# A change to a kernel

A Trainium2 kernel in raw Bass. Each change is traced through the code before it is run; then its result is given, and at the end why.

## The inputs

From the reference program:

~~~python
kernel_name = 'mk_gnn_resnorm_d4_gnn_r64_70d48a'
~~~

The reference program's inputs, by name, type and shape:

~~~text
x: float32 [50000, 128]
src: int32 [25000]
dst: int32 [25000]
edge_type_1344: int32 [25000]
edge_type_9: int32 [25000]
edge_weight1: float32 [25000, 1]
L0_gnn_basis: float32 [4, 128, 128]
L0_gnn_comp: float32 [1344, 4]
L0_gnn_bias: float32 [128]
L0_gnn_gamma: float32 [128]
L0_gnn_beta: float32 [128]
L1_gnn_W_neigh: float32 [128, 128]
L1_gnn_W_self: float32 [128, 128]
L1_gnn_b: float32 [128]
L2_gnn_W_msg: float32 [128, 128]
L2_gnn_b_msg: float32 [128]
L2_gnn_edge_embed: float32 [9, 128]
L2_gnn_W_ih: float32 [384, 128]
L2_gnn_W_hh: float32 [384, 128]
L2_gnn_b_ih: float32 [384]
L2_gnn_b_hh: float32 [384]
L3_gnn_W_lin: float32 [128, 128]
L3_gnn_b_lin: float32 [128]
L3_gnn_W_gate: float32 [1, 128]
L3_gnn_b_gate: float32 [1]
L3_gnn_W_out: float32 [128, 128]
L3_gnn_b_out: float32 [128]
~~~

## The kernel

This version passes the check below. Parts that the changes do not touch are left out, as marked.

~~~python
import struct
from contextlib import ExitStack
import concourse.bass as bass
from concourse import mybir
F32 = mybir.dt.float32
BF16 = mybir.dt.bfloat16
I32 = mybir.dt.int32
U16 = mybir.dt.uint16
ALU = mybir.AluOpType
ACT = mybir.ActivationFunctionType
P = 128
N = 50000
E = 25000
D = 128
EPS = 1e-5
TYPES = 9
RELS, BASES = 1344, 4
G = 8
BLOCK = P * G
BLOCKS = -(-N // BLOCK)
NPAD = BLOCKS * BLOCK
TILES = BLOCKS * G
HALVES = TILES // 4
TAIL = (N - (BLOCKS - 1) * BLOCK) // G
LAST = NPAD - 1
ECOLS = -(-E // P)
ELAST = E - (P - 1) * ECOLS
ETILES = ECOLS
MTILES = -(-2 * E // P)
MCOLS = 392
SCOLS = 256
DST, SRC, REV = 0, 1, 2
SHIFT_D = 512
CENTRE, SHIFT_S = 25088, 256
RING = 28
SET = RING // 2
LAG = 6
# ... lines 38 to 44 stand in the diff
PAD_S = float_of((LAST - CENTRE + SHIFT_S) << 16)
def runs(count):
    whole = count // 16 * 16
    return [(a, b) for a, b in ((0, whole), (whole, count)) if b > a]
class Half:
    def __init__(self, i, u):
        self.i, self.u = i, u
# ... lines 52 to 54 left out
    def minus(self, lag):
        return Half(self.i + (self.u - lag) // 4, (self.u - lag) % 4)
    def live(self):
        return not isinstance(self.i, int) or 0 <= self.k < HALVES
    def landed(self):
        return self.i * 16 + 16
def each_half(eng, stage, lag):
    peeled = -(-(lag + 4) // 4)
    for k in range(4 * peeled):
        stage(Half(k // 4, k % 4))
    with eng.Fori(peeled, HALVES // 4) as i:
        for u in range(4):
            stage(Half(i, u))
    for k in range(HALVES // 4 * 4, HALVES + lag):
        stage(Half(k // 4, k % 4))
def wait(eng, sem, value):
    if not isinstance(value, int) or value > 0:
        eng.wait_ge(sem, value)
def build(nc, x_in, src_in, dst_in, rel_in, type_in, weight_in, basis_in, comp_in, bias0_in, gamma_in,
          beta_in, wneigh_in, wself_in, b1_in, wmsg_in, bmsg_in, emb_in, wih_in, whh_in, bih_in, bhh_in,
          wlin_in, blin_in, wgate_in, bgate_in, wout_in, bout_in, out):
    with ExitStack() as ctx:
        def sb(name, shape, dt=F32):
            return ctx.enter_context(nc.sbuf_tensor(name, shape, dt))
        def sem(name):
            return ctx.enter_context(nc.semaphore(name))
        x1_rows = nc.dram_tensor("x1_rows", [NPAD, D], F32).ap()
# ... lines 82 to 85 left out
        wide = [ctx.enter_context(nc.psum_tensor(f"wide{n}", [P, 4, 256], F32)) for n in range(2)]
        bank = [ctx.enter_context(nc.psum_tensor(f"bank{n}", [P, 512], F32)) for n in range(4)]
        ident = sb("ident", [P, P])
        ones = sb("ones", [P, P])
        iota = sb("iota", [P, BLOCK])
        block_base = sb("block_base", [P, 64])
        eps_col = sb("eps_col", [P, 1])
        key_dst = sb("key_dst", [P, ETILES])
        key_src = sb("key_src", [P, ETILES])
        key_all = sb("key_all", [P, MCOLS])
        at_edge = sb("at_edge", [P, ETILES], I32)
# ... lines 97 to 105 stand in the diff
        basis = sb("basis", [P, BASES * D])
        column = sb("column", [P, 16])
        xb = sb("xb", [P, 4, 4 * D])
# ... lines 109 to 117 stand in the diff
        inverse = sb("inverse", [P, 4, 4])
        offset = sb("offset", [P, 4, 4])
        big = sb("big", [P, ETILES * MSG])
        messages = big[:, :].rearrange("p (e f) -> p e f", f=MSG)
        def part(offset, *shape):
            size = 1
            for n in shape:
                size *= n
            piece = big[:, offset:offset + size]
            if len(shape) == 2:
                piece = piece.rearrange("p (a b) -> p a b", a=shape[0])
            if len(shape) == 3:
                piece = piece.rearrange("p (a b c) -> p a b c", a=shape[0], b=shape[1])
            return piece, offset + size
        landed = [sem(f"landed{j}") for j in range(FLIGHT)]
        raw_rel, at = part(0, ECOLS)
        raw_src, at = part(at, ECOLS)
        raw_dst, at = part(at, ECOLS)
        raw_type, at = part(at, ECOLS)
        weight, at = part(at, ECOLS)
        coef, at = part(at, ECOLS, BASES)
        payload_out, at = part(at, ECOLS, 8)
        keys0, at = part(at, 3 * SCOLS)
        keys1, at = part(at, 3 * SCOLS)
        position, at = part(at, 3 * SCOLS)
        gray, at = part(at, 3 * SCOLS)
        flips, at = part(at, 3 * SCOLS)
        edge_no, at = part(at, ECOLS)
        place, at = part(at, 2, ECOLS)
        scratch, at = part(at, 4, MCOLS)
        table_dst, at = part(at, SCOLS)
        table_src, at = part(at, SCOLS)
        table_all, at = part(at, 2 * SCOLS)
        last_keys, at = part(at, 8)
# ... lines 152 to 157 stand in the diff
        keys = [keys0, keys1]
        def ints(piece):
            return piece.bitcast(I32)
# ... lines 161 to 163 left out
        vector_chain = sem("vector_chain")
# ... lines 165 to 169 left out
        compared = sem("compared")
# ... lines 171 to 177 left out
        for m in range(1, 17):
            first = DST if m < 16 else SRC
# ... lines 180 to 187 left out
                steps.append(("flip", m, DST))
        steps.append(("turn", None, SRC))
# ... lines 190 to 196 stand in the diff
                for j in range(RING):
                    first = isinstance(i, int)
                    if j % SET == 0:
                        s = j // SET
                        pool.tensor_copy(ring_at[:, j:j + SET], index_of(i, s)).then_inc(indices, 1)
                        pool.wait_ge(indices, i * 2 + (2 * base + s + 1))
                    free(i, j)
                    if j >= LAG or not first:
                        pool.wait_ge(landed[(j - LAG) % FLIGHT],
                                     i * (16 * TURNS) + 16 * (base * TURNS + (j - LAG) // FLIGHT + 1))
                        pool.sem_inc(arrived, 1)
# ... lines 208 to 223 left out
        with nc.Block() as block:
# ... lines 225 to 240 left out
            def _(pool):
# ... lines 242 to 277 left out
                pool.tensor_copy(ints(payload_out)[:, :, 1], ints(raw_type)).then_inc(payload_made, 1)
            @block.tensor
            def _(pe):
                pe.wait_ge(iotas, 2)
                for n, (source, first) in enumerate(turns):
                    pe.wait_ge(turn, n + 1)
                    if n >= 2:
                        pe.wait_ge(moved, n - 1)
                    for a in range(first, 3):
                        for h in range(2):
                            last = pe.transpose(wide[n % 2][:, a, h * P:(h + 1) * P],
# ... lines 289 to 295 stand in the diff
                        pe.matmul(bank[c][0:1, 0:NCNT], lhsT=ones[:, 0:1], rhs=before[:, m % 2, :],
                                  start=m == a, stop=m == b - 1).then_inc(compared, 1)
# ... lines 298 to 315 left out
            def _(dve):
                chain = [0]
                def then_wait(instruction):
                    chain[0] += 1
                    instruction.then_inc(vector_chain, 1)
                    dve.wait_ge(vector_chain, chain[0])
                def bits(target, source, a, op0, b=None, op1=None):
                    if op1 is None:
                        return dve.tensor_scalar(target, source, a, None, op0)
                    return dve.tensor_scalar(target, source, a, b, op0, op1)
                SHR, SHL, SAR, AND = (ALU.logical_shift_right, ALU.logical_shift_left, ALU.arith_shift_right,
# ... lines 327 to 357 left out
                for n, (kind, value, first) in enumerate(steps):
                    source, target = keys[n % 2], keys[1 - n % 2]
# ... lines 360 to 382 left out
                def places_of_pairs(target, table, width, other):
                    mask, key, high = sign_mask[:, 0:width], ints(scratch)[:, 0, 0:width], ints(scratch)[:, 1, 0:width]
# ... lines 385 to 389 left out
                    then_wait(dve.tensor_scalar(scratch[:, 2, 0:width], high, 0.0, -2.0 * SHIFT_S, ALU.is_ge, ALU.mult))
                    then_wait(dve.scalar_tensor_tensor(target, high, float(CENTRE + SHIFT_S), scratch[:, 2, 0:width],
                                                       ALU.add, ALU.add))
                def places_of_edges(target, table, width, edge):
                    high = ints(scratch)[:, 3, 0:width]
                    if edge is not None:
                        bits(edge, ints(table), 0x7FFF, AND).then_inc(vector_chain, 1)
                        chain[0] += 1
                    then_wait(bits(high, ints(table), 15, SHR))
                    then_wait(dve.tensor_scalar(target, high, float(-SHIFT_D), None, ALU.add))
                places_of_edges(key_dst[:, :], table_dst[:, 0:ETILES], ETILES, at_edge[:, :])
                places_of_pairs(key_src[:, :], table_src[:, 0:ETILES], ETILES, at_dst[:, :])
                places_of_pairs(key_all[:, :], table_all[:, 0:MCOLS], MCOLS, at_all[:, :])
# ... lines 403 to 418 stand in the diff
        row_turned = sem("row_turned")
        row_moved = sem("row_moved")
        based = sem("based")
        scaled = sem("scaled")
        summed = sem("summed")
# ... lines 424 to 432 stand in the diff
            with eng.Fori(1, tiles // RING) as i:
                for j in range(RING):
# ... lines 435 to 439 left out
        with nc.Block() as block:
            @block.sync
            def _(sp):
                sp.dma_start(basis[:, :].rearrange("i (b o) -> i b o", b=BASES),
                             basis_in.rearrange("b i o -> i b o")).then_inc(basis_in_sem, 16)
                for c, source in enumerate((bias0_in, gamma_in, beta_in)):
                    sp.dma_start(column[:, c:c + 1], source.rearrange("(p o) -> p o", o=1)).then_inc(basis_in_sem, 16)
# ... lines 447 to 483 left out
            def _(act):
                def stage(i, j):
                    if not isinstance(i, int) or i < ETILES // RING:
                        act.wait_ge(row_turned, i * RING + (j + 1))
                        wait(act, based, i * RING + (j - 1))
                        act.activation(pair[0][:, j % 2, 0:P], bank[j % 2][:, 0:P], ACT.Copy).then_inc(row_moved, 1)
# ... lines 490 to 498 left out
                act.wait_ge(data_moved, 2 * ETILES // RING)
                each_tile(act, stage, ETILES, 1)
# ... lines 501 to 511 stand in the diff
                    wait(dve, message_made, i * RING + (j - 1))
# ... lines 513 to 518 left out
                    dve.tensor_tensor(messages[:, bass.ds(i * RING + j, 1), 0:D], sums[:, q, 0:1, :],
# ... lines 520 to 595 stand in the diff
            return rows[bass.ds(b * BLOCK, BLOCK), :].rearrange("(p g) d -> p (g d)", g=G)
        def block_view(buffer, v):
            return buffer[:, 2 * v:2 * v + 2, :].rearrange("p h d -> p (h d)")
        def tail_of(h):
            return TAIL if isinstance(h.i, int) and h.k // 2 == BLOCKS - 1 else P
        y_made = sem("y_made")
# ... lines 602 to 609 left out
        class Norm:
            def __init__(self, passes, rows, product_made):
                self.passes = passes
                self.rows, self.product_made = rows, product_made
                self.stored = [sem(f"norm{passes}_stored{v}") for v in range(2)]
# ... lines 615 to 627 left out
            def wait(self, eng, signal, halves):
                if not isinstance(halves, int) or halves > 0:
                    eng.wait_ge(signal, halves + self.passes * HALVES)
# ... lines 631 to 661 left out
            def store(self, sp, h):
# ... lines 663 to 665 left out
                tail = P if self.rows.shape[0] == NPAD else tail_of(h)
                sp.dma_start(rows_of_block(self.rows, h.i * 2 + v, tail),
                             block_view(ob, v)[0:tail, :]).then_inc(self.stored[v], 16)
# ... lines 669 to 675 stand in the diff
        ht_stored = [sem(f"ht_stored{u}") for u in range(4)]
# ... lines 677 to 681 left out
        first_registers = {}
        with nc.Block() as block:
            @block.sync
            def _(sp):
                def stage(h):
                    v = h.u // 2
                    if h.u % 2 == 0 and h.live():
                        wait(sp, x0_turned, h.k - 2)
                        tail = tail_of(h)
                        sp.dma_start(block_view(xb, v)[0:tail, :],
                                     rows_of_block(x_in, h.i * 2 + v, tail)).then_inc(x0_in[v], 16)
# ... lines 693 to 698 left out
                each_half(sp, stage, 3)
                for u in range(4):
# ... lines 701 to 707 stand in the diff
                    if h.live():
                        seg0.add_up(pe, registers, h)
                        pe.wait_ge(x0_in[h.u // 2], h.landed())
# ... lines 711 to 716 left out
                    if b.live():
                        seg0.wait_moved(pe, b.k + 1)
# ... lines 719 to 725 left out
            def _(act):
                def stage(h):
# ... lines 728 to 736 left out
                    if b.live():
                        act.wait_ge(sum_turned, b.k + 1)
                        wait(act, ht_made, b.k - 1)
                        act.activation(pair[1][:, b.u % 2, :], bank[2 + b.u % 2][:, :], ACT.Relu,
                                       bias=column[:, 0:1]).then_inc(relu_made, 1)
# ... lines 742 to 748 stand in the diff
                    b = h.minus(2)
                    if b.live():
# ... lines 751 to 753 left out
                        dve.tensor_tensor(yb[:, b.u, :], bank[b.u % 2][:, :], pair[1][:, b.u % 2, :],
                                          ALU.add).then_inc(ht_made, 1)
# ... lines 756 to 761 left out
                        else:
                            dve.bn_stats(out=moments[:, bass.ds(b.k, 1), :].rearrange("p a s -> p (a s)"),
                                         in_=yb[:, b.u, :]).then_inc(moments_made, 1)
# ... lines 765 to 773 stand in the diff
        batch_chain = sem("batch_chain")
        with nc.Block() as block:
            @block.vector
            def _(dve):
                mean, variance = mean_var[:, 0, 0, 0:1], mean_var[:, 0, 0, 1:2]
                dve.bn_aggr(out=mean_var[:, 0, 0, :], in_=moments[:, :, :]).then_inc(moments_added, 1)
# ... lines 780 to 782 left out
                dve.tensor_tensor(norm_scale, inverse[:, 0, 0:1], column[:, 1:2], ALU.mult).then_inc(batch_chain, 1)
                dve.wait_ge(batch_chain, 2)
                dve.tensor_tensor(offset[:, 0, 0:1], mean, norm_scale, ALU.mult).then_inc(batch_chain, 1)
                dve.wait_ge(batch_chain, 3)
                dve.tensor_tensor(norm_offset, column[:, 2:3], offset[:, 0, 0:1], ALU.subtract)
            @block.scalar
            def _(act):
# ... lines 790 to 796 stand in the diff
        norm1 = Norm(0, x1_rows, h_turned)
        ht_slot = [pair[1 + u // 2][:, u % 2, :] for u in range(4)]
        with nc.Block() as block:
# ... lines 800 to 821 stand in the diff
                def stage(h):
                    if h.live():
                        act.wait_ge(ht_back[h.u], h.landed())
# ... lines 825 to 835 left out
            def _(pe):
                def stage(h):
                    pe.wait_ge(batch_done, h.k + 1)
                    norm1.wait(pe, y_made, h.k - 3)
                    for t in range(4):
                        last = pe.transpose(bank[h.u][:, t * P:(t + 1) * P], pair[0][:, h.u % 2, t * P:(t + 1) * P],
                                            ident[:, :])
                    last.then_inc(h_turned, 1)
                each_half(pe, stage, 0)
            @block.vector
            def _(dve):
# ... lines 847 to 853 stand in the diff
        w_neigh, at = part(0, D)
        w_self, at = part(at, D)
        row_wide, at = part(at, 4 * D)
        row_rest, at = part(at, 4 * D)
        row_part, at = part(at, 3, 2 * D)
        row_pick, at = part(at, 4 * D)
        row_split, at = part(at, 2 * D)
        row_ones, at = part(at, P // 2)
# ... lines 862 to 868 left out
            def then_wait(instruction):
                instruction.then_inc(chain, 1)
                counted[0] += 1
                dve.wait_ge(chain, counted[0])
# ... lines 873 to 884 left out
        with nc.Block() as block:
            @block.sync
            def _(sp):
                sp.dma_start(w_neigh[:, :], wneigh_in).then_inc(weights1_in, 16)
                sp.dma_start(w_self[:, :], wself_in).then_inc(weights1_in, 16)
                for t in range(4):
                    for r in range(SPLIT_ROWS):
                        sp.dma_start(bias_wide[r:r + 1, t * D:(t + 1) * D],
                                     b1_in.rearrange("(o d) -> o d", o=1)).then_inc(weights1_in, 16)
                sp.wait_ge(weights1_in, 14 * 16)
            @block.vector
            def _(dve):
                dve.wait_ge(weights1_in, 14 * 16)
# ... lines 898 to 904 stand in the diff
        degree_made = sem("degree_made")
# ... lines 906 to 912 left out
        with nc.Block() as block:
# ... lines 914 to 920 stand in the diff
            @block.sync
            def _(sp):
                def stage(h):
                    if h.live():
                        norm2.wait(sp, y_made, h.k - 3)
                        load_half(sp, x1_rows, h, x1_back)
                    b = h.minus(6)
                    if h.u % 2 == 0 and b.live():
                        norm2.store(sp, b)
                each_half(sp, stage, 6)
                norm2.finish(sp)
            @block.tensor
            def _(pe):
                registers = first_registers["pe"]
# ... lines 935 to 996 left out
            def _(dve):
                registers = first_registers["dve"]
# ... lines 999 to 1011 left out
        w_rows, at = part(0, 7, D)
        w_turned, at = part(at, 7, D)
        W_MSG, W_I, W_H = 0, 1, 4
        RESET, UPDATE, NEW = 0, 1, 2
        type_rows, at = part(at, D)
        msg_bias, at = part(at, D)
        gate_bias, at = part(at, 6)
        x_t, at = part(at, 4, 512)
        counts_t, at = part(at, 2, 512)
        counts_now, at = part(at, 2 * 4 * TYPES)
        counts_now = counts_now.rearrange("p (n t c) -> p n t c", n=2, t=4)
        agg_t, at = part(at, 2, 512)
        msg_t, at = part(at, 2, 512)
        reset_t, at = part(at, 2, 512)
        update_t, at = part(at, 2, 512)
        before_tanh, at = part(at, 2, 512)
        new_t, at = part(at, 2, 512)
        h_t, at = part(at, 2, 512)
        between, at = part(at, 4, 512)
# ... lines 1031 to 1034 left out
        sum_banks = [wide_bank[0], wide_bank[2]]
# ... lines 1036 to 1039 left out
        with nc.Block() as block:
# ... lines 1041 to 1053 left out
            def _(pe):
                pe.wait_ge(weights2_in, 19 * 16)
                for w in range(7):
                    last = pe.transpose(bank[w // 4][:, w % 4 * D:(w % 4 + 1) * D], w_rows[:, w, :], ident[:, :])
                last.then_inc(weights2_turned, 1)
            @block.scalar
            def _(act):
                act.wait_ge(weights2_turned, 1)
                for b, count in enumerate((4, 3)):
                    act.activation(w_turned[:, 4 * b:4 * b + count, :].rearrange("p w o -> p (w o)"),
                                   bank[b][:, 0:count * D], ACT.Copy)
            @block.vector
            def _(dve):
                dve.wait_ge(weights2_in, 19 * 16)
                dve.tensor_tensor(type_rows[0:TYPES, :], type_rows[0:TYPES, :], msg_bias[0:TYPES, :], ALU.add)
# ... lines 1069 to 1075 stand in the diff
        x2_turned = sem("x2_turned")
        x2_moved = sem("x2_moved")
        counts_copied = sem("counts_copied")
        counts_turned = sem("counts_turned")
# ... lines 1080 to 1093 left out
        norm3 = Norm(2, x3_rows, h_back)
        with nc.Block() as block:
# ... lines 1096 to 1102 stand in the diff
                              (3 * ETILES + MCOLS) // RING)
            @block.sync
            def _(sp):
                def stage(h):
                    if h.live():
                        norm3.wait(sp, y_made, h.k - 3)
                        load_half(sp, x2_rows, h, x2_back)
                    b = h.minus(6)
                    if h.u % 2 == 0 and b.live():
                        norm3.store(sp, b)
                each_half(sp, stage, 6)
                norm3.finish(sp)
            @block.tensor
            def _(pe):
                registers = first_registers["pe"]
# ... lines 1118 to 1227 left out
            def _(dve):
                registers = first_registers["dve"]
# ... lines 1230 to 1257 left out
        pooled_rows = big[:, 0:ETILES * XROW].rearrange("p (e f) -> p e f", f=XROW)
        at = ETILES * XROW
        w_pool, at = part(at, D)
        bias_diag, at = part(at, 4 * D)
        attention, at = part(at, 2 * P)
        has_edges, at = part(at, 2, 5)
        has_edges_t, at = part(at, 2, P)
# ... lines 1265 to 1298 left out
        with nc.Block() as block:
            @block.sync
            def _(sp):
                sp.dma_start(w_lin, wlin_in).then_inc(weights3_in, 16)
                sp.dma_start(w_out, wout_in).then_inc(weights3_in, 16)
                for r in range(5):
                    sp.dma_start(b_lin[:, r:r + 1], blin_in.rearrange("(p o) -> p o", o=1)).then_inc(weights3_in, 16)
                    sp.dma_start(b_out_rows[r:r + 1, :], bout_in.rearrange("(o d) -> o d", o=1)).then_inc(weights3_in, 16)
                sp.dma_start(gate_row[0:1, 0:D], wgate_in).then_inc(weights3_in, 16)
                sp.dma_start(gate_row[0:1, D:XROW], bgate_in.rearrange("(o d) -> o d", o=1)).then_inc(weights3_in, 16)
# ... lines 1309 to 1377 left out
            def _(dve):
# ... lines 1379 to 1393 left out
                def then_wait(instruction):
                    chain[0] += 1
                    instruction.then_inc(max_chain, 1)
                    dve.wait_ge(max_chain, chain[0])
# ... lines 1398 to 1445 left out
                dve.sem_inc(max_ready, 1)
                dve.wait_ge(max_moved, 3)
                then_wait(dve.tensor_tensor(highest, up_to, from_on, ALU.max))
                for h in range(2):
                    most = two(highest)[:, h, :]
                    for end, from_far in ((0, far_columns[:, h:h + 1]), (P - 1, far_columns[:, 2 + h:3 + h])):
                        then_wait(dve.tensor_scalar(other_key, key_t[:, h, :], key_t[:, h, end:end + 1], NEVER,
                                                    ALU.not_equal, ALU.mult))
# ... lines 1454 to 1462 stand in the diff
        has_edges_made = sem("has_edges_made")
        pooled_turned = sem("pooled_turned")
# ... lines 1465 to 1467 left out
        with nc.Block() as block:
            @block.sync
            def _(sp):
                def stage(h):
                    if h.live():
                        norm4.wait(sp, y_made, h.k - 3)
                        load_half(sp, x3_rows, h, x3_back)
                    b = h.minus(6)
                    if h.u % 2 == 0 and b.live():
                        norm4.store(sp, b)
                each_half(sp, stage, 6)
                norm4.finish(sp)
            @block.tensor
            def _(pe):
                registers = first_registers["pe"]
# ... lines 1483 to 1533 left out
            def _(dve):
                registers = first_registers["dve"]
# ... lines 1536 to 1548 stand in the diff
                                          ALU.add).then_inc(denominator_made, 1)
# ... lines 1550 to 1553 left out
                        dve.tensor_tensor(has_edges[:, par, 0:4], wide[par][:, :, D], share[:, par, :],
                                          ALU.mult).then_inc(has_edges_made, 1)
# ... lines 1556 to 1561 left out
_OUTS = [((50000, 128), "float32")]
def kernel(**inputs):
# ... lines 1564 to 1573 left out
    for i, (shape, dtype) in enumerate(_OUTS):
# ... lines 1575 to 1578 left out
    got = tuple(r.results[0][f"out_{i}_dram"] for i in range(len(_OUTS)))
    return got[0]
~~~

## The check

Each version is built for the chip and then run in the instruction-level simulator with its race detector on. The run must end, and the outputs must be finite and agree with the reference within bounds. A version can fail by a data race, a semaphore race, a deadlock, NaN or inf, wrong values, a read of memory that it has not written, or a refusal by the build. The simulator fills memory that was never written with NaN and refuses most reads of bytes that still belong to an earlier tile. The race detector takes semaphore waits and drains, with what follows from them, as order. Queue order serves between TensorE's matmuls and transposes, except in the row-tile case below; on another engine it does not order a compute instruction's write after an earlier compute instruction's read, whatever the distance. It also counts as data races, when nothing orders them, two engines on one PSUM bank and 32-partition quadrant, reads included; two matmuls from different row tiles of one tiling mode into one bank and quadrant; and two Pool instructions in which different Q7 cores both read or both write the same 16 partitions, the cores being counted from each operand's start partition. A wait on an engine's compute instruction covers its earlier compute instructions. Most reads of SBUF or PSUM bytes last written under another tensor's name are refused, padding included.

## Change 1, to the kernel above

~~~diff
--- before.py
+++ after.py
@@ -38,7 +38,11 @@
 FLIGHT = 7
 MSG = D + TYPES
 XROW = D + 1
-NCNT = 400
+PAIRS = TILES // 2
+SPAN = 2
+SPAN_ALL = 3
+NCNT = 200
+ENTRY = 4
 def float_of(bits):
     return struct.unpack("<f", struct.pack("<I", bits))[0]
 PAD_D = float_of((LAST + SHIFT_D) << 15)
@@ -97,9 +101,9 @@
         edge_data = sb("edge_data", [P, ETILES, 8])
         at_dst = sb("at_dst", [P, ETILES], I32)
         at_all = sb("at_all", [P, MCOLS], I32)
-        first_dst = sb("first_dst", [1, NCNT], U16)
-        first_src = sb("first_src", [1, NCNT], U16)
-        first_all = sb("first_all", [1, NCNT], U16)
+        pairs_dst = sb("pairs_dst", [1, NCNT * ENTRY], U16)
+        pairs_src = sb("pairs_src", [1, NCNT * ENTRY], U16)
+        pairs_all = sb("pairs_all", [1, NCNT * ENTRY], U16)
         type_counts = sb("type_counts", [P, TILES, TYPES])
         ring = sb("ring", [P, RING, XROW])
         ring_at = sb("ring_at", [P, RING], I32)
@@ -109,9 +113,11 @@
         yb = sb("yb", [P, 4, 4 * D])
         ob = sb("ob", [P, 4, 4 * D])
         pair = [sb(f"pair{n}", [P, 2, 4 * D]) for n in range(3)]
-        selector = sb("selector", [P, 5, P])
+        selector = sb("selector", [P, 2, SPAN_ALL * 2 * P])
+        more_selector = sb("more_selector", [P, 2 * P])
         key_rel = sb("key_rel", [P, 2, MCOLS])
-        moments = sb("moments", [P, HALVES - 2 + 8, 6])
+        moments = ob[:, :, :].rearrange("p a b -> p (a b)")[:, 0:(HALVES - 2 + 8) * 6].rearrange(
+            "p (n s) -> p n s", s=6)
         tile_stats = sb("tile_stats", [P, 4, 4, 6])
         mean_var = sb("mean_var", [P, 4, 4, 2])
         root = sb("root", [P, 4, 4])
@@ -152,6 +158,7 @@
         last_tile, at = part(at, 8)
         last_work, at = part(at, 3, 8)
         before, at = part(at, 2, NCNT)
+        pair_work, at = part(at, 6, NCNT)
         coef_ring, at = part(at, RING, BASES)
         assert at <= ETILES * MSG
         sign_mask = sb("sign_mask", [P, MCOLS], I32)
@@ -190,7 +197,8 @@
         turns = [(n % 2, first) for n, (kind, _, first) in enumerate(steps) if kind == "turn"]
         SPLIT = len(turns) - 3
         FINAL = len(turns) - 1
-        counts = ((0, 2, first_dst, ETILES - 1), (2, 4, first_src, ETILES - 1), (4, 8, first_all, MTILES - 1))
+        counts = ((0, 2, pairs_dst, ETILES, SPAN), (2, 4, pairs_src, ETILES, SPAN),
+                  (4, 8, pairs_all, MTILES, SPAN_ALL))
         TURNS = RING // FLIGHT
         def gather_rounds(pool, rounds, rows, index_of, slot_of, free, arrived, base, after=None):
             def one_round(i):
@@ -289,7 +297,7 @@
                                                 keys[source][:, a * SCOLS + h * P:a * SCOLS + (h + 1) * P], ident[:, :])
                     last.then_inc(turned, 1)
                 n = 0
-                for c, (a, b, _, _) in enumerate(counts):
+                for c, (a, b, _, _, _) in enumerate(counts):
                     for m in range(a, b):
                         n += 1
                         pe.wait_ge(comparing, n)
@@ -403,16 +411,33 @@
                 places_of_edges(last_work[:, 0, 0:2], last_keys[:, 0:2], 2, None)
                 places_of_pairs(last_work[:, 0, 2:8], last_keys[:, 2:8], 6, None)
                 then_wait(dve.tensor_copy(ints(last_work)[:, 1, :], last_work[:, 0, :]))
-                then_wait(bits(ints(last_work)[:, 2, :], ints(last_work)[:, 1, :], 7, SHR))
+                then_wait(bits(ints(last_work)[:, 2, :], ints(last_work)[:, 1, :], 8, SHR))
                 then_wait(dve.tensor_copy(last_tile, ints(last_work)[:, 2, :]))
                 for m in range(8):
                     if m >= 2:
                         dve.wait_ge(compared, m - 1)
                     dve.tensor_scalar(before[:, m % 2, :], iota[:, 0:NCNT], last_tile[:, m:m + 1], None,
                                       ALU.is_gt).then_inc(comparing, 1)
-                for c, (_, b, table, most) in enumerate(counts):
+                first, base, more, so_far, work, zero = (pair_work[0:1, n, :] for n in range(6))
+                dve.memset(pair_work[0:1, :, :], 0.0)
+                for c, (_, b, table, tiles, span) in enumerate(counts):
+                    entry = table.rearrange("o (n f) -> o n f", f=ENTRY)
                     dve.wait_ge(compared, b)
-                    dve.tensor_scalar(table[:, :], bank[c][0:1, 0:NCNT], float(most), None, ALU.min)
+                    then_wait(dve.tensor_scalar(first, bank[c][0:1, 0:NCNT], float(tiles - 1), None, ALU.min))
+                    then_wait(dve.tensor_scalar(base, first, float(tiles - span), None, ALU.min))
+                    then_wait(dve.tensor_tensor(more[:, 0:NCNT - 1], first[:, 1:NCNT], base[:, 0:NCNT - 1],
+                                                ALU.subtract))
+                    then_wait(dve.tensor_scalar(more, more, float(1 - span), 0.0, ALU.add, ALU.max))
+                    then_wait(dve.tensor_tensor_scan(so_far[:, 1:NCNT], more[:, 0:NCNT - 1], zero[:, 1:NCNT], 0.0,
+                                                     ALU.add, ALU.max))
+                    then_wait(dve.tensor_tensor(work, base, so_far, ALU.subtract))
+                    dve.tensor_copy(entry[:, :, 0], so_far)
+                    dve.tensor_copy(entry[:, :, 1], base)
+                    then_wait(dve.tensor_scalar(entry[:, :, 2], work, float(span), None, ALU.add))
+                    then_wait(dve.tensor_tensor(work[:, 0:NCNT - 1], base[:, 1:NCNT], base[:, 0:NCNT - 1],
+                                                ALU.subtract))
+                    then_wait(dve.tensor_tensor(entry[:, 0:NCNT - 1, 3], work[:, 0:NCNT - 1], more[:, 0:NCNT - 1],
+                                                ALU.subtract))
         data_arrived = sem("data_arrived")
         data_moved = sem("data_moved")
         rows_arrived = sem("rows_arrived")
@@ -424,9 +449,9 @@
         message_made = sem("message_made")
         hot_chain = sem("hot_chain")
         basis_in_sem = sem("basis_in_sem")
-        products = sb("products", [P, 2, 2, D])
-        sums = sb("sums", [P, 2, 2, D])
-        type_col = sb("type_col", [P, ETILES])
+        products = pair[1][:, :, 0:2 * D].rearrange("p q (b d) -> p q b d", b=2)
+        sums = pair[2][:, :, 0:2 * D].rearrange("p q (b d) -> p q b d", b=2)
+        type_col = key_rel[:, 0, 0:ETILES]
         def each_tile(eng, stage, tiles, lag):
             for j in range(RING):
                 stage(0, j)
@@ -501,11 +526,11 @@
             @block.vector
             def _(dve):
                 dve.wait_ge(data_moved, 2 * ETILES // RING)
-                dve.tensor_scalar(type_col[:, :], ints(edge_data[:, :, 1]), 0.0, float(TYPES - 1), ALU.max,
+                dve.tensor_scalar(type_col, ints(edge_data[:, :, 1]), 0.0, float(TYPES - 1), ALU.max,
                                   ALU.min).then_inc(hot_chain, 1)
                 dve.wait_ge(hot_chain, 1)
                 for t in range(TYPES):
-                    dve.tensor_scalar(messages[:, :, D + t], type_col[:, :], float(t), None, ALU.is_equal)
+                    dve.tensor_scalar(messages[:, :, D + t], type_col, float(t), None, ALU.is_equal)
                 def stage(i, j):
                     q = j % 2
                     dve.wait_ge(scaled, i * RING + (j + 1))
@@ -520,76 +545,99 @@
                                       sums[:, q, 1:2, :], ALU.add).then_inc(message_made, 1)
                 each_tile(dve, stage, ETILES, 0)
         keys_made = sem("keys_made")
-        first_built = sem("first_built")
-        first_used = sem("first_used")
-        more_built = sem("more_built")
-        more_used = sem("more_used")
+        pairs_built = sem("pairs_built")
+        pairs_used = sem("pairs_used")
         sums_moved = sem("sums_moved")
         class Segments:
-            def __init__(self, passes, more_before, keys, table, source, target, weights=None, arrived=None):
-                self.keys, self.table, self.source = keys, table, source
-                self.weights, self.arrived = weights, arrived
+            def __init__(self, passes, keys, table, span, source, target, arrived=None):
+                self.passes = passes
+                self.keys, self.table, self.span, self.source = keys, table, span, source
                 self.count = keys.shape[1]
                 self.target = target
-                self.passes, self.more_before = passes, more_before
+                self.arrived = arrived
+                self.passed = sem(f"tiles_passed{passes}") if arrived is not None else None
+                self.more_built = sem(f"more_built{passes}")
+                self.more_used = sem(f"more_used{passes}")
             def wait_moved(self, eng, halves):
                 if not isinstance(halves, int) or halves > 0:
                     eng.wait_ge(sums_moved, halves + self.passes * HALVES)
-            def wait_used(self, eng, e):
-                if not isinstance(e, int) or e > 0:
-                    eng.wait_ge(more_used, e + self.more_before)
-            def _wait_first(self, eng, signal, n):
+            def _wait_pair(self, eng, signal, n):
                 if not isinstance(n, int) or n > 0:
-                    eng.wait_ge(signal, n + self.passes * TILES)
-            def edge_tiles(self, eng, registers, h):
-                eng.load(registers, self.table[0:1, bass.ds(h.k * 4, 5)])
-                return [eng.snap(r, min_val=0, max_val=self.count - 1) for r in registers]
+                    eng.wait_ge(signal, n + self.passes * PAIRS)
+            def entries(self, eng, registers, h):
+                eng.load(registers, self.table[0:1, bass.ds(h.k * (2 * ENTRY), 2 * ENTRY + 1)])
+                got = [eng.snap(r, min_val=0, max_val=self.count - 1) for r in registers]
+                for n in (1, ENTRY + 1):
+                    got[n] = eng.snap(registers[n], min_val=0, max_val=self.count - self.span)
+                return got
+            def tile_of(self, value):
+                return nc.s_assert_within(
+                    value, 0, self.count - 1,
+                    skip_runtime_bounds_check_because="phase 1 makes the table with every first tile under the count")
             def build(self, dve, registers, h):
                 v = h.u // 2
                 if h.u % 2 == 0:
-                    self._wait_first(dve, first_built, h.i * 16 + (8 * v - 7))
+                    self._wait_pair(dve, pairs_built, h.i * 8 + (4 * v - 3))
                     dve.tensor_scalar(key_rel[:, v, 0:self.count], self.keys, block_base[:, bass.ds(h.i * 2 + v, 1)],
                                       None, ALU.subtract).then_inc(keys_made, 1)
                     dve.wait_ge(keys_made, h.i * 2 + (v + 1 + self.passes * BLOCKS))
-                first = self.edge_tiles(dve, registers, h)
-                def selector_of(slot, g, e):
-                    nodes, key = iota[:, g * P:(g + 1) * P], key_rel[:, v, bass.ds(e, 1)]
-                    if self.weights is None:
-                        return dve.tensor_scalar(selector[:, slot, :], nodes, key, None, ALU.is_equal)
-                    return dve.tensor_scalar(selector[:, slot, :], nodes, key, self.weights[:, bass.ds(e, 1)],
-                                             ALU.is_equal, ALU.mult)
-                for t in range(4):
-                    g = h.u % 2 * 4 + t
-                    self._wait_first(dve, first_used, h.k * 4 + (t - 3))
-                    selector_of(t, g, first[t]).then_inc(first_built, 1)
-                    with dve.If(first[t] < first[t + 1]):
-                        with dve.Fori(first[t] + 1, first[t + 1] + 1) as e:
-                            self.wait_used(dve, e)
-                            selector_of(4, g, e).then_inc(more_built, 1)
-                return first
-            def wait_sums(self, eng, h, first):
-                self._wait_first(eng, first_used, h.k * 4 + 4)
-                self.wait_used(eng, first[4] + 1)
+                entry = self.entries(dve, registers, h)
+                for j in range(2):
+                    so_far, base, to_tile, _, so_far_next = entry[j * ENTRY:(j + 1) * ENTRY + 1]
+                    start = (h.u % 2 * 4 + 2 * j) * P
+                    nodes = iota[:, start:start + 2 * P]
+                    self._wait_pair(dve, pairs_used, h.k * 2 + (j - 1))
+                    dve.tensor_tensor(
+                        selector[:, j, 0:self.span * 2 * P].rearrange("p (s n) -> p s n", s=self.span),
+                        nodes.unsqueeze(1).to_broadcast([P, self.span, 2 * P]),
+                        key_rel[:, v, bass.ds(base, self.span)].unsqueeze(2).to_broadcast([P, self.span, 2 * P]),
+                        ALU.is_equal).then_inc(pairs_built, 1)
+                    with dve.If(so_far < so_far_next):
+                        with dve.Fori(so_far, so_far_next) as m:
+                            e = self.tile_of(m + to_tile)
+                            dve.wait_ge(self.more_used, m + 1)
+                            dve.tensor_scalar(more_selector[:, :], nodes, key_rel[:, v, bass.ds(e, 1)], None,
+                                              ALU.is_equal).then_inc(self.more_built, 1)
+                return entry[2 * ENTRY]
+            def wait_sums(self, eng, h, more):
+                self._wait_pair(eng, pairs_used, h.k * 2 + 2)
+                eng.wait_ge(self.more_used, more + 1)
             def start(self, pe):
-                pe.sem_inc(more_used, 1)
+                pe.sem_inc(self.more_used, 1)
             def add_up(self, pe, registers, h):
-                first = self.edge_tiles(pe, registers, h)
+                entry = self.entries(pe, registers, h)
                 self.wait_moved(pe, h.k - 1)
-                for t in range(4):
-                    sums_of_tile = self.target(h.u % 2, t)
-                    self._wait_first(pe, first_built, h.k * 4 + (t + 1))
+                for j in range(2):
+                    so_far, base, to_tile, _, so_far_next = entry[j * ENTRY:(j + 1) * ENTRY + 1]
+                    self._wait_pair(pe, pairs_built, h.k * 2 + (j + 1))
                     if self.arrived is not None:
-                        pe.wait_ge(self.arrived, first[t] + 1)
-                    last = pe.matmul(sums_of_tile, lhsT=selector[:, t, :], rhs=self.source(first[t]), start=True,
-                                     stop=False, skip_group_check=True)
-                    last.then_inc(first_used, 1)
-                    with pe.If(first[t] < first[t + 1]):
-                        with pe.Fori(first[t] + 1, first[t + 1] + 1) as e:
-                            pe.wait_ge(more_built, e + (self.more_before - self.passes))
+                        pe.wait_ge(self.arrived, base + self.span)
+                    for s in range(self.span):
+                        for t in range(2):
+                            n = (2 * s + t) * P
+                            last = pe.matmul(self.target(h.u % 2, 2 * j + t), lhsT=selector[:, j, n:n + P],
+                                             rhs=self.source(base + s), start=s == 0, stop=False,
+                                             skip_group_check=True)
+                    last.then_inc(pairs_used, 1)
+                    with pe.If(so_far < so_far_next):
+                        with pe.Fori(so_far, so_far_next) as m:
+                            e = self.tile_of(m + to_tile)
+                            pe.wait_ge(self.more_built, m + 1)
                             if self.arrived is not None:
                                 pe.wait_ge(self.arrived, e + 1)
-                            pe.matmul(sums_of_tile, lhsT=selector[:, 4, :], rhs=self.source(e), start=False,
-                                      stop=False, skip_group_check=True).then_inc(more_used, 1)
+                            for t in range(2):
+                                last = pe.matmul(self.target(h.u % 2, 2 * j + t), lhsT=more_selector[:, t * P:(t + 1) * P],
+                                                 rhs=self.source(e), start=False, stop=False,
+                                                 skip_group_check=True)
+                                if t == 0 and self.arrived is not None:
+                                    last.then_inc(self.passed, 1)
+                            last.then_inc(self.more_used, 1)
+                if self.arrived is not None:
+                    self.wait_sums(pe, h, entry[2 * ENTRY])
+                    advance = entry[3] + entry[ENTRY + 3]
+                    with pe.If(advance > 0):
+                        with pe.Fori(0, advance):
+                            pe.sem_inc(self.passed, 1)
         def rows_of_block(rows, b, partitions=P):
             if isinstance(b, int):
                 return rows[b * BLOCK:b * BLOCK + partitions * G, :].rearrange("(p g) d -> p (g d)", g=G)
@@ -669,7 +717,7 @@
             def finish(self, sp):
                 for v in range(2):
                     sp.wait_ge(self.stored[v], 16 * ((BLOCKS + 1 - v) // 2))
-        seg0 = Segments(0, 0, key_dst[:, :], first_dst,
+        seg0 = Segments(0, key_dst[:, :], pairs_dst, SPAN,
                         lambda e: messages[:, bass.ds(e, 1), :].rearrange("p a f -> p (a f)"),
                         lambda half, t: wide[half][:, t, 0:MSG])
         x0_in = [sem(f"x0_in{v}") for v in range(2)]
@@ -701,7 +749,7 @@
                     sp.wait_ge(ht_stored[u], 16 * len(range(u, HALVES, 4)))
             @block.tensor
             def _(pe):
-                registers = first_registers["pe"] = [pe.alloc_register(f"pe_first{n}") for n in range(5)]
+                registers = first_registers["pe"] = [pe.alloc_register(f"pe_first{n}") for n in range(2 * ENTRY + 1)]
                 seg0.start(pe)
                 def stage(h):
                     par = h.u % 2
@@ -742,7 +790,7 @@
                 each_half(act, stage, 1)
             @block.vector
             def _(dve):
-                registers = first_registers["dve"] = [dve.alloc_register(f"dve_first{n}") for n in range(5)]
+                registers = first_registers["dve"] = [dve.alloc_register(f"dve_first{n}") for n in range(2 * ENTRY + 1)]
                 def stage(h):
                     if h.live():
                         seg0.build(dve, registers, h)
@@ -765,9 +813,10 @@
                 each_half(dve, stage, 2)
         def load_half(sp, rows, h, signal):
             first = (h.k - h.u % 2) // 2 if isinstance(h.k, int) else h.i * 2 + h.u // 2
-            block_rows = rows_of_block(rows, first)
+            valid = P if rows.shape[0] == NPAD else tail_of(h)
+            block_rows = rows_of_block(rows, first, valid)
             part_of = slice(h.u % 2 * 4 * D, (h.u % 2 + 1) * 4 * D)
-            sp.dma_start(xb[:, h.u, :], block_rows[:, part_of]).then_inc(signal[h.u], 16)
+            sp.dma_start(xb[0:valid, h.u, :], block_rows[:, part_of]).then_inc(signal[h.u], 16)
         norm_scale, norm_offset = column[:, 8:9], column[:, 9:10]
         moments_added = sem("moments_added")
         spread_made = sem("spread_made")
@@ -790,7 +839,7 @@
                 act.wait_ge(moments_added, 1)
                 act.activation(root[:, 0, 0:1], mean_var[:, 0, 0, 1:2], ACT.Sqrt,
                                bias=eps_col[:, 0:1]).then_inc(spread_made, 1)
-        x0_back = [sem(f"x0_back{v}") for v in range(2)]
+        x0_back = [sem(f"x0_back{u}") for u in range(4)]
         ht_back = [sem(f"ht_back{u}") for u in range(4)]
         batch_done = sem("batch_done")
         h_turned = sem("h_turned")
@@ -800,22 +849,18 @@
             @block.sync
             def _(sp):
                 def stage(h):
-                    v = h.u // 2
                     if h.live():
                         wait(sp, batch_done, h.k - 3)
                         sp.dma_start(ht_slot[h.u], ht_halves[h.k] if isinstance(h.k, int) else
                                      ht_halves[bass.ds(h.k, 1), :, :].rearrange("o p c -> (o p) c")).then_inc(
                                          ht_back[h.u], 16)
+                        norm1.wait(sp, y_made, h.k - 3)
+                        load_half(sp, x_in, h, x0_back)
                     if h.u % 2 == 0:
-                        if h.live():
-                            norm1.wait(sp, y_made, h.k - 2)
-                            tail = tail_of(h)
-                            sp.dma_start(block_view(xb, v)[0:tail, :],
-                                         rows_of_block(x_in, h.i * 2 + v, tail)).then_inc(x0_back[v], 16)
-                        b = h.minus(4)
+                        b = h.minus(6)
                         if b.live():
                             norm1.store(sp, b)
-                each_half(sp, stage, 4)
+                each_half(sp, stage, 6)
                 norm1.finish(sp)
             @block.scalar
             def _(act):
@@ -847,7 +892,7 @@
                 def stage(h):
                     b = h.minus(1)
                     if b.live():
-                        dve.wait_ge(x0_back[b.u // 2], b.landed())
+                        dve.wait_ge(x0_back[b.u], b.landed())
                     norm1.on_vector(dve, b, h.minus(3), lambda h: bank[h.u][:, :])
                 each_half(dve, stage, 3)
         SPLIT_ROWS = 3
@@ -898,7 +943,7 @@
                 dve.memset(ones_split[:, :], 1.0)
                 split_rows(dve, split1_chain, [0])
         rows1_arrived = sem("rows1_arrived")
-        seg1 = Segments(1, ETILES, key_all[:, :], first_all,
+        seg1 = Segments(1, key_all[:, :], pairs_all, SPAN_ALL,
                         lambda e: ring[:, bass.ds(e % RING, 1), :].rearrange("p a f -> p (a f)"),
                         lambda half, t: wide[half][:, t, 0:XROW], arrived=rows1_arrived)
         x1_back = [sem(f"x1_back{u}") for u in range(4)]
@@ -914,7 +959,7 @@
             @block.gpsimd
             def _(pool):
                 def rows_free(i, j):
-                    seg1.wait_used(pool, i * RING + (j - RING + 2))
+                    wait(pool, seg1.passed, i * RING + (j - RING + 1))
                 gather_rounds(pool, MCOLS // RING, x1_rows,
                               lambda i, s: at_all[:, bass.ds(i * RING + s * SET, SET)],
                               lambda j: ring[:, j, 0:D], rows_free, rows1_arrived, 3 * ETILES // RING)
@@ -1069,7 +1114,7 @@
                 dve.tensor_tensor(reset_bias, gate_bias[:, 0:1], gate_bias[:, 3:4], ALU.add)
                 dve.tensor_tensor(update_bias, gate_bias[:, 1:2], gate_bias[:, 4:5], ALU.add)
         rows2_arrived = sem("rows2_arrived")
-        seg2 = Segments(2, ETILES + MTILES, key_dst[:, :], first_dst,
+        seg2 = Segments(2, key_dst[:, :], pairs_dst, SPAN,
                         lambda e: ring[:, bass.ds(e % RING, 1), 0:D].rearrange("p a f -> p (a f)"),
                         lambda half, t: sum_banks[half][:, t * D:(t + 1) * D], arrived=rows2_arrived)
         x2_back = [sem(f"x2_back{u}") for u in range(4)]
@@ -1096,7 +1141,7 @@
             @block.gpsimd
             def _(pool):
                 def rows_free(i, j):
-                    seg2.wait_used(pool, i * RING + (j - RING + 2))
+                    wait(pool, seg2.passed, i * RING + (j - RING + 1))
                 gather_rounds(pool, ETILES // RING, x2_rows,
                               lambda i, s: ints(edge_data[:, bass.ds(i * RING + s * SET, SET), 0]),
                               lambda j: ring[:, j, 0:D], rows_free, rows2_arrived,
@@ -1454,9 +1499,16 @@
                         then_wait(dve.scalar_tensor_tensor(most, other_key, from_far, most, ALU.add, ALU.max))
                 then_wait(dve.tensor_tensor(two(highest), g_t, two(highest), ALU.subtract))
                 dve.sem_inc(max_ready, 1)
-        seg3 = Segments(3, 2 * ETILES + MTILES, key_src[:, :], first_src,
+        with nc.Block() as block:
+            @block.vector
+            def _(dve):
+                with dve.Fori(0, ETILES // SET) as n:
+                    rows = pooled_rows[:, bass.ds(n * SET, SET), :]
+                    dve.tensor_tensor(rows, rows, attention[:, bass.ds(n * SET, SET)].unsqueeze(2).to_broadcast(
+                        [P, SET, XROW]), ALU.mult)
+        seg3 = Segments(3, key_src[:, :], pairs_src, SPAN,
                         lambda e: pooled_rows[:, bass.ds(e, 1), :].rearrange("p a f -> p (a f)"),
-                        lambda half, t: wide[half][:, t, 0:XROW], weights=attention)
+                        lambda half, t: wide[half][:, t, 0:XROW])
         x3_back = [sem(f"x3_back{u}") for u in range(4)]
         denominator_made = sem("denominator_made")
         share3_made = sem("share3_made")
@@ -1536,13 +1588,13 @@
                 def stage(h):
                     par = h.u % 2
                     if h.live():
-                        first = seg3.build(dve, registers, h)
+                        more = seg3.build(dve, registers, h)
                     b = h.minus(3)
                     if b.live():
                         dve.wait_ge(x3_back[b.u], b.landed())
                     norm4.on_vector(dve, b, h.minus(4), lambda h: bank[2 + h.u % 2][:, :])
                     if h.live():
-                        seg3.wait_sums(dve, h, first)
+                        seg3.wait_sums(dve, h, more)
                         seg3.wait_moved(dve, h.k - 1)
                         wait(dve, has_edges_made, h.k - 1)
                         dve.tensor_scalar(degree[:, par, :], wide[par][:, :, D], 1e-16, None,
~~~

### Trace

1. The hunks, in order.
- Constants: PAIRS = 196, SPAN 2, SPAN_ALL 3, NCNT 200, ENTRY 4.
- Tables `pairs_*` [1, 800] U16 replace `first_*`.
- `selector` [P, 2, 768], new `more_selector` [P, 256]; `moments` becomes a view of `ob`.
- `pair_work` (6 x 200) inside `big`.
- `counts` gains a span; shift 7 becomes 8; VectorE builds four-field entries from `bank[c]`.
- `products`, `sums`, `type_col` become views of `pair[1]`, `pair[2]`, `key_rel`.
- `Segments` rewritten: `pairs_built`, `pairs_used`, per-pass `more_built`, `more_used`, `passed`; matmuls with `start=s == 0`.
- Nine registers per engine instead of five.
- `load_half` gains `valid`; `x0_back` has four semaphores; store lag 6.
- `rows_free` waits on `passed`.
- New block multiplies `pooled_rows` by `attention`; seg3 loses `weights`.

2. Space. Sizes: BLOCKS 49, TILES 392, HALVES 98, ETILES 196. In `big`, parts come to 16x196 + 8x... : five raw 980, coef 784, payload 1568, five key arrays 3840, edge_no 196, place 392, scratch 1568, tables 1024, small 48, before 400, pair_work 1200, coef_ring 112 = about 12112, under 196x137 = 26852. SBUF growth in bytes per partition: tables 3x(1600-800) = +2400; selector 6144-2560 = +3584; more_selector +1024; moments -2496; products and sums -4096; type_col -784. Net -368, so no growth. `moments` needs 104x6 = 624 of 2048 elements of `ob`.

3. Table block, neighbours on VectorE. `dve.memset(pair_work[0:1, :, :], 0.0)` carries no increment. The next instruction is `then_wait(dve.tensor_scalar(first, bank[c]..., ALU.min))`, which writes `first` = `pair_work[0:1, 0, :]`, bytes the memset also writes. The only wait between them is `dve.wait_ge(compared, b)` with b = 2. Does that cover the memset? `compared` reaches 2 after TensorE waited `comparing` 2, the compare of m = 1, which precedes the memset. It does not. This is a write after a write on one engine with no wait. The check's text denies queue order for a write after a read and is silent on write after write; the Trainium skill ("VectorE: DVE Perf Modes") states the same-engine read-after-write hazard and not this one. The access stays possible as a race. Later reads of `zero`, `so_far[0]`, `more[199]` follow the first `then_wait`, which covers the memset.

4. Table block, write after read. `tensor_copy(entry[:, :, 0], so_far)` and `(..., base)` are covered by the following `then_wait`, before `work` is rewritten and before the next c rewrites `base`. `more, more` in place follows a wait. `entry[199, 3]` is never written; the highest load is h.k = 97: 776..784, and 199x4+3 = 799 lies beyond. Closed.

5. Table values. `base = min(first, tiles - span)`; `more = max(first_next - base + 1 - span, 0)`, the tiles past base+span-1 up to first_next. Extra tile e = m + base - so_far + span runs from base+span to first_next, correct. Advance = base_next - base - more: with more > 0 it is span-1 before clipping; at the clip base_next = tiles-span, first_next <= tiles-1 gives base_next - base - more >= 0. The U16 field holds. MTILES = 391, base+3 <= 391 <= MCOLS.

6. Semaphores. `pairs_used` wait 2k+j-1 frees slot j used by pair 2k+j-2, whose count is 2k+j-1: correct. `key_rel` wait h.i*8+4v-3: block b = 2i+v rewrites the slot of block b-2, whose pairs end at count 4(b-2)+4 = 4b-4; the wait 4b-3 is a later instruction and covers the extra-tile reads too. `more_used` starts at 1; build m waits m+1, met after use m-1. `start` for seg1..3 is left out; each has its own semaphore. `passed`: total after a half is base of the next half, and the t == 0 increment for extra tile e covers the earlier matmuls, releasing only tiles below; tile T into its slot needs T-27, tile T-28 done. Lookahead of 3 plus LAG 6 fits in RING 28. No deadlock shows.

7. Accumulation, seg0: target `wide[half][:, t, 0:MSG]`. `wide` is [P, 4, 256] fp32, 1 KiB per t, so t = 0, 1 share one 2 KiB bank and t = 2, 3 the next. Pair j writes t = 2j and 2j+1, one bank. Issue order for j = 0:
- s=0, t=0, start True: clears the bank's bits, writes columns 0..136, sets their bits.
- s=0, t=1, start True: clears the whole bank's bits again, tile 0's included, writes columns 256..392.
- s=1, t=0, start False: bits clear, so it overwrites tile 0's partial sum.
- s=1, t=1: accumulates.
The Trainium skill ("PSUM — Partial Sum Buffer") states that a first matmul clears the bits of the whole bank over the written quadrants, that two open groups in one bank and quadrant cannot both use it, and that no error is raised. Both write all 128 partitions. The earlier code finished tile t, extras included, before starting t+1; the new interleave does not. `skip_group_check=True` keeps the group check out.

8. Size of the loss. Even node tiles lose the contribution of edge tile `base`. A pair spans 256 nodes, about 128 edges on average (25000/196), and tile `base` holds on average about half of them, mostly for the lower node tile, the even one. Most messages to even tiles vanish in every pair. The same holds for seg1 and seg3 (XROW 129 in `wide`) and for seg2, where `sum_banks[half]` holds four 128-column tiles in one bank. Values stay finite: the lost sums are replaced by zeros or partial sums, degree and denominators are guarded as before. Wrong values on every schedule.

9. Aliases. `moments` is written and read under the name `ob`; `bn_aggr` reads it in a block before norm1 writes `ob`. The tail writes (entries 96..103) are left out. `products`/`sums` live in `pair[1]`, `pair[2]` in the message block, where the printed ScalarE line uses `pair[0]`; the rest is left out. `type_col` is written before its reads, behind `hot_chain`.

10. `load_half` on `x_in`. TAIL = 848/8 = 106; halves 96 and 97 are static ints, so `tail_of` applies; partitions 106..127 keep earlier data under `xb`. `y_made` wait k-3 frees slot u of half k-4. `landed` = 16i+16 per u fits four semaphores. Store lag 6 only delays; `Norm.on_vector` is left out.

11. New block. Each trip reads and writes its own 14 rows in place, 14x14 = 196 tiles; `attention` has 256 columns, read 0..195. Its writer is left out. It stands in its own block. Registers grow to nine plus snaps; the limit is not given.

12. Weighing. The memset followed by the write of `first` is an earlier, possible race, resting on a write-after-write case the check does not name. The cleared bits of step 7 are certain on every schedule and drop a large share of every aggregation. The forecast is finite but wrong values, with a data race in the table block as the second candidate.

Verdict before the run: it gives wrong values (chance of passing: 4 in 100).

### Result

The version failed with a data race.

~~~text
RaceCondition: Single-core race (core 0)
WRITE(big) without proper synchronization with prior op WRITE(big) which is DVE instruction #373, but this WRITE is only synchronized with DVE instructions through #370.
Prior Instruction I-1254 : DVE Memset out=[dt.float32@big_set+10792:[[26852, 1], [1, 1200]]] mode=Const constant=0 
Current Instruction I-1256 : DVE TensorScalarPtr wait:S[compared]>=2 out=[dt.float32@big_set+10792:[[26852, 1], [1, 200]]] in=[dt.float32@bank0_set:[[512, 1], [1, 200]], 195] op0=AluOpType.min reverse0=False op1=AluOpType.bypass reverse1=False apply_transpose=False is_tensor_scalar_addr=False is_scalar_tensor_tensor=False is_tensor_tensor_scan=False negate_second_output=False  update:S[vector_chain]++1
~~~

## Trying a fix

Step 3 found it: I-1254 is the `pair_work` memset, instruction #373; I-1256 rewrites its first 200 of 1200 elements at 10792, synchronized only through #370. The memset needs a counted wait. Step 7's interleaved starts are mended too: one bit-clearing start per pair, leaving its second tile to overwrite.

~~~diff
--- before.py
+++ after.py
@@ -420,5 +420,5 @@
                                       ALU.is_gt).then_inc(comparing, 1)
                 first, base, more, so_far, work, zero = (pair_work[0:1, n, :] for n in range(6))
-                dve.memset(pair_work[0:1, :, :], 0.0)
+                then_wait(dve.memset(pair_work[0:1, :, :], 0.0))
                 for c, (_, b, table, tiles, span) in enumerate(counts):
                     entry = table.rearrange("o (n f) -> o n f", f=ENTRY)
@@ -617,5 +617,5 @@
                             n = (2 * s + t) * P
                             last = pe.matmul(self.target(h.u % 2, 2 * j + t), lhsT=selector[:, j, n:n + P],
-                                             rhs=self.source(base + s), start=s == 0, stop=False,
+                                             rhs=self.source(base + s), start=s == 0 and t == 0, stop=False,
                                              skip_group_check=True)
                     last.then_inc(pairs_used, 1)
~~~

The counted wait orders the memset before `first` is written. The two tiles of a pair share one bank, so the single start clears both; tile 1 overwrites at s = 0, and later matmuls, extras included, add. In seg2 the second pair clears bits of finished tiles only. Risks are left-out matmuls that rely on other bits, a `to_tile` equal to `count` against its snap limit, and other races hidden so far. The repair probably passes. Chance of passing: 77 in 100.

The patched version passed the check.

The run confirms that the patched version passes; it was not run on a chip. The counted wait cures the race. The order is needed, since the next VectorE instruction rewrites part of the memset's bytes. The `start` line was not tested alone, so its need is not proven by a run. "clears bits of finished tiles only": the second pair's start in seg2 also clears the bits of its own tiles 2 and 3.

## Why change 1 failed

The message and the check's text together give the rule: of two VectorE writes to the same bytes, the first must be covered by a semaphore wait or a drain before the second. Before the change no memset stood here, and each table was written once, from `bank[c]`. The Trainium skill ("VectorE: DVE Perf Modes") measures stale same-engine reads after writes; harm from this write after a write on a chip is not settled.

The trace in hindsight. Step 3 found the exact pair and showed that `compared` 2 does not cover the memset. It then judged only that "The access stays possible as a race". Step 12 ranked it below the cleared bits of step 7, as "a write-after-write case the check does not name". The trace left open, without settling it, whether an unnamed case is allowed.

The check lists waits and drains as order and grants queue order only to TensorE, so VectorE had no exemption. The missing wait holds on every schedule. It lies in the first printed block, and wrong values appear only at the end of the run. The patched version mends both places, so no run shows the values that step 7 forecast.

Corrections:
- Step 8 said degree and denominators are guarded. Only the `1e-16` line is printed.
- Step 8's "Most messages to even tiles vanish in every pair" is at best an average: a pair whose `base` tile holds few of its edges loses few. In seg1 a pair has about 50000/196 = 255 entries, so tile `base` holds about a quarter of them, not half.
- Step 2's small parts are 8 + 8 + 24 = 40, not 48. The total is 12104, not 12112, which puts `pair_work` at offset 10792 and still fits under 26852.

To carry over. When a change makes one engine other than TensorE write the same bytes twice, as with a memset followed by a write to part of it, check that a semaphore wait or a drain covers the first write. A missing wait in an early block is met before any wrong-value fault, which shows only at the end.
